# A change to a kernel

A Trainium2 kernel in raw Bass for eight cores. Each change is traced through the code before it is run; then its result is given, and at the end why.

## The inputs

From the reference program:

~~~python
kernel_name = 'mk_seq_postln_d1_jaxref_r8_28b925'
_drawn_inputs = setup_inputs
def setup_inputs(seed: int=0):
    np.random.seed(seed)
    _w = jnp.asarray
    def _L0_attn_setup():
        import math
        import jax, jax.numpy as jnp
        import numpy as np
        B, T, C, H = (8, 128, 128, 16)
        HD = C // H
        key = jax.random.key(seed)
        ks = jax.random.split(key, 7)
        return {'x': jax.random.normal(ks[0], (B, T, C), dtype=jnp.float32), 'Wattn': jax.random.normal(ks[1], (C, 3 * C), dtype=jnp.float32) * 0.02, 'battn': jax.random.normal(ks[2], (3 * C,), dtype=jnp.float32) * 0.02, 'Wproj': jax.random.normal(ks[3], (C, C), dtype=jnp.float32) * 0.02, 'bproj': jax.random.normal(ks[4], (C,), dtype=jnp.float32) * 0.02, 'embk': jax.random.normal(ks[5], (T, HD), dtype=jnp.float32) * 0.02, 'embv': jax.random.normal(ks[6], (T, HD), dtype=jnp.float32) * 0.02}
    _L0_attn_in = _L0_attn_setup()
    def _L0_ffn_setup():
        import jax, jax.numpy as jnp
        import numpy as np
        B, S, H, I, E_ROUTED, TOP_K = (8, 256, 128, 256, 8, 2)
        def _expert(x, Wg, Wu, Wd):
            return jax.nn.silu(x @ Wg.T) * (x @ Wu.T) @ Wd.T
        key = jax.random.key(seed)
        ks = jax.random.split(key, 9)
        s = 0.02
        return {'x': jax.random.normal(ks[0], (B, S, H), dtype=jnp.float32), 'Wg_s': jax.random.normal(ks[1], (I, H), dtype=jnp.float32) * s, 'Wu_s': jax.random.normal(ks[2], (I, H), dtype=jnp.float32) * s, 'Wd_s': jax.random.normal(ks[3], (H, I), dtype=jnp.float32) * s, 'Wg': jax.random.normal(ks[4], (E_ROUTED, I, H), dtype=jnp.float32) * s, 'Wu': jax.random.normal(ks[5], (E_ROUTED, I, H), dtype=jnp.float32) * s, 'Wd': jax.random.normal(ks[6], (E_ROUTED, H, I), dtype=jnp.float32) * s, 'Wr': jax.random.normal(ks[7], (E_ROUTED, H), dtype=jnp.float32) * s, 'rb': jnp.zeros((E_ROUTED,), dtype=jnp.float32)}
    _L0_ffn_in = _L0_ffn_setup()
    _d = {'L0_attn_x': _L0_attn_in['x'], 'L0_attn_Wattn': _L0_attn_in['Wattn'], 'L0_attn_battn': _L0_attn_in['battn'], 'L0_attn_Wproj': _L0_attn_in['Wproj'], 'L0_attn_bproj': _L0_attn_in['bproj'], 'L0_attn_embk': _L0_attn_in['embk'], 'L0_attn_embv': _L0_attn_in['embv'], 'L0_ffn_Wg_s': _L0_ffn_in['Wg_s'], 'L0_ffn_Wu_s': _L0_ffn_in['Wu_s'], 'L0_ffn_Wd_s': _L0_ffn_in['Wd_s'], 'L0_ffn_Wg': _L0_ffn_in['Wg'], 'L0_ffn_Wu': _L0_ffn_in['Wu'], 'L0_ffn_Wd': _L0_ffn_in['Wd'], 'L0_ffn_Wr': _L0_ffn_in['Wr'], 'L0_ffn_rb': _L0_ffn_in['rb']}
    _x0 = _d['L0_attn_x']
    _d['L0_attn_x'] = jax.random.normal(jax.random.fold_in(jax.random.key(seed), 1), (16, 256, 128), dtype=_x0.dtype)
    del _x0
    return _d
def setup_inputs(seed=0):
    import zlib
    import numpy as np
    out = dict(_drawn_inputs(seed))
    spreads = {'L0_ffn_rb': (0.0, 0.8)}
    factors = {'L0_attn_Wattn': 7.242,
     'L0_attn_battn': 8.0,
     'L0_attn_Wproj': 6.179,
     'L0_attn_bproj': 2.747,
     'L0_attn_embk': 8.0,
     'L0_attn_embv': 8.0,
     'L0_ffn_Wg_s': 6.703,
     'L0_ffn_Wu_s': 6.509,
     'L0_ffn_Wd_s': 6.449,
     'L0_ffn_Wg': 8.0,
     'L0_ffn_Wu': 8.0,
     'L0_ffn_Wd': 8.0,
     'L0_ffn_Wr': 8.0}
    for name, (base, spread) in spreads.items():
        noise = np.random.default_rng([zlib.crc32(name.encode()), seed]).standard_normal(out[name].shape)
        drawn = base * np.exp(spread * noise) if base else spread * noise
        out[name] = jnp.asarray(drawn.astype(out[name].dtype))
    for name, factor in factors.items():
        out[name] = (out[name] * factor).astype(out[name].dtype)
    return out
~~~

## The kernel

This version passes the check below. Parts that the changes do not touch are left out, as marked.

~~~python
from contextlib import ExitStack
import concourse.bass as bass
from concourse import mybir
ALU = mybir.AluOpType
ACT = mybir.ActivationFunctionType
AX = mybir.AxisListType
F32 = mybir.dt.float32
F16 = mybir.dt.float16
BF16 = mybir.dt.bfloat16
I32 = mybir.dt.int32
CORES = 8
P = 128
EPS = 1e-5
H = 16
class LayerNorm:
    STEPS = 10
    ROOT_BITS = float(0x5f3759df - (1 << 22))
    def __init__(self, sb, name, rows):
        self.rows = rows
        self.stats = sb(name + "_stats", [P, rows, 6], F32)
        self.mean_var = sb(name + "_mean_var", [P, rows, 2], F32)
        work = sb(name + "_work", [P, 4, rows], F32)
        self.half, self.root, self.prod, self.square = (work[:, i, :] for i in range(4))
    def before(self, step):
        made = [self.rows, self.rows, 1, 1, 1, 1, 1, 2, 2, 1]
        return sum(made[:step])
    def count(self):
        return self.before(self.STEPS)
def layer_norm_step(nc, dve, chain, base, src, src_ready, w, step):
    if step > 1:
        dve.wait_ge(chain, base + w.before(step))
    if step == 0:
        for i in range(w.rows):
            dve.wait_ge(*src_ready(i))
            nc.vector.bn_stats(w.stats[:, i, :], src[:, i, :]).then_inc(chain, 1)
    elif step == 1:
        for i in range(w.rows):
            dve.wait_ge(chain, base + i + 1)
            nc.vector.bn_aggr(w.mean_var[:, i, :], w.stats[:, i, :]).then_inc(chain, 1)
    elif step == 2:
        nc.vector.tensor_scalar(w.half, w.mean_var[:, :, 1], EPS, 0.5, ALU.add, ALU.mult).then_inc(chain, 1)
    elif step == 3:
        nc.vector.tensor_scalar(w.root.bitcast(I32), w.half.bitcast(I32), -0.5, w.ROOT_BITS, ALU.mult,
                                ALU.add).then_inc(chain, 1)
    elif step == 4:
        nc.vector.tensor_tensor(w.prod, w.half, w.root, ALU.mult).then_inc(chain, 1)
    elif step == 5:
        nc.vector.tensor_tensor(w.square, w.prod, w.root, ALU.mult).then_inc(chain, 1)
# ... lines 49 to 55 left out
    elif step == 8:
        nc.vector.tensor_tensor(w.square, w.prod, w.root, ALU.mult).then_inc(chain, 1)
        nc.vector.tensor_scalar(w.half, w.root, -1.5 ** 3, None, ALU.mult).then_inc(chain, 1)
    elif step == 9:
        nc.vector.scalar_tensor_tensor(out=w.root, in0=w.square, scalar=-2.0 / 3.0, in1=w.half, op0=ALU.add,
                                       op1=ALU.mult).then_inc(chain, 1)
def layer_norm_apply(nc, dve, root_ready, value, dst, src, w, done):
    dve.wait_ge(root_ready, value)
    for i in range(w.rows):
        nc.vector.tensor_scalar(dst[:, i, :], src[:, i, :], w.mean_var[:, i, 0:1], w.root[:, i:i + 1], ALU.subtract,
                                ALU.mult).then_inc(done, 1)
def attention_and_experts(nc, x, first, Wkv, xT1, bv, Wp, bp, ekrows, evrows, Wup, Wdn, WrT, rb,
                          ident_in, masks_in, quad_mask_in, seld_in, causal_in, tri_in, out):
    B, T, C = x.shape
    D = C // H
    REL = T - P
    G = T // 8
    PAIRS = G // 2
    SCALE = 1.0 / float(D) ** 0.5
    QUADS = H // 4
    E1, I = Wup.shape[2], Wup.shape[3]
    E = E1 - 1
    TILES = B * T // P
    CH = T // P
    TOK = T
    UNITS = 2 * E1
    SUMS = E1 * CH
    RANK = 5
    LAG, KEPT = 4, 10
    HELD = 5
    FLUSH = 1
    assert B == 2 and C == P and T == 2 * P and D == 8 and I == 2 * P
    ctx = ExitStack()
    with ctx:
        def sem(name):
            return ctx.enter_context(nc.semaphore(name))
        def sb(name, shape, dt):
            return ctx.enter_context(nc.sbuf_tensor(name, shape, dt))
# ... lines 94 to 108 left out
        rden = [sb(f"rden{n}", [P, T], F32) for n in range(B)]
        yT2 = [sb(f"yT2_{n}", [P, T], F32) for n in range(B)]
        xpb = [sb(f"xpb{n}", [P, 2, C], F32) for n in range(B)]
        ln = [LayerNorm(sb, f"ln{n}", CH) for n in range(B)]
        ln2 = [LayerNorm(sb, f"ln2_{c}", CH) for c in range(B)]
        eps_col = sb("eps_col", [P, 1], F32)
        std = sb("std", [P, CH], F32)
# ... lines 116 to 138 left out
        ESW = T + 8
# ... lines 140 to 148 left out
        q_quad = quads[:, 0:QUADS * G * 32].rearrange("p (q g c) -> p q g c", q=QUADS, g=G)
        q_spread, k_spread = (quads[:, at:at + QUADS * T].rearrange("p (q t) -> p q t", q=QUADS)
                              for at in (QUADS * G * 32, QUADS * (G * 32 + T)))
        q2rep = [sb("q2rep0", [P, H, T // 2], F16), sb("q2rep1", [P, H, T], F16)]
        q2 = [sb(f"q2_{m}", [P, G, P], F16) for m in range(B)]
# ... lines 154 to 156 left out
        WB = [P * (g // (G // 2) + 1) for g in range(G)]
        PB = [sum(WB[:g]) for g in range(G)]
# ... lines 159 to 161 left out
        z1 = sb("z1", [P, H // 4, T], F32)
        z2 = sb("z2", [P, H, 2 * 4, 8], F32)
        S = [ctx.enter_context(nc.psum_tensor(f"S{i}", [P, 512], F32)) for i in range(4)]
        TB = [ctx.enter_context(nc.psum_tensor(f"TB{i}", [P, 512], F32)) for i in range(3)]
        XB = ctx.enter_context(nc.psum_tensor("XB", [P, 512], F32))
# ... lines 167 to 170 left out
        hid = [by_unit[:, TOK * i:TOK * (i + 1)] for i in range(4 + HELD, 4 + 2 * HELD)]
        hidh, hidl = ([quads[:, TOK * i:TOK * (i + 1)] for i in range(at, at + KEPT)] for at in (0, KEPT))
        SEL = TB + [XB]
        GU, DB = TB + S[0:2], S[2:4]
        rows = XB[:, 0:2 * C].rearrange("p (i c) -> p i c", i=2)
        LG = XB[:, T:T + TILES * E]
        qd = [nc.dram_tensor(f"qd{m}", [2, D, H, (T // 2, T)[m]], F16, kind="Internal").ap() for m in range(B)]
        qk_by_channel = [nc.dram_tensor(f"{name}_by_channel", [2, P, T], F16, kind="Internal").ap() for name in "qk"]
        y1d = [nc.dram_tensor(f"y1d{n}", [H // 4, P, T], F32, kind="Internal").ap() for n in range(B)]
        rdend = [nc.dram_tensor(f"rdend{n}", [H, T], F32, kind="Internal").ap() for n in range(B)]
        Z2_ROW = H * 2 * 4 * 8
        Y2_BLOCK = 32 * Z2_ROW + 4 * 8
        y2d = [nc.dram_tensor(f"y2d{n}", [4, Y2_BLOCK], F32, kind="Internal").ap() for n in range(B)]
        def by_channel(n):
            src = y1d[n][0, 0, 0:1]
            return bass.AP(tensor=src.tensor, offset=src.offset, ap=[[T, D], [32 * T, H], [1, T]])
        def own_windows(n, a, half):
            src = y2d[n][2 * a, 4 * 8 * half:4 * 8 * half + 1]
            return bass.AP(tensor=src.tensor, offset=src.offset, ap=[[2 * 4 * 8, D * H], [D * Z2_ROW + 8, 8], [1, 8]])
        def by_window(y):
            return y[:, :].rearrange("p (w a j) -> p a w j", a=2, j=8)
        def turned_windows(y):
            return y[:, :].rearrange("p (a w j) -> p a w j", a=2, j=8)
        xT_in = [sem("first_in"), sem("xT1_in")]
        xb_in = [sem("xb_in0"), sem("xb_in1")]
        wkv_in = sem("wkv_in")
        bv_in = sem("bv_in")
        bp_in = sem("bp_in")
        masks_ready = sem("masks_ready")
        quad_mask_ready = sem("quad_mask_ready")
        seld_ready = sem("seld_ready")
        causal_ready = sem("causal_ready")
        ident_ready = sem("ident_ready")
        ek_in = sem("ek_in")
# ... lines 205 to 247 left out
        y1_spill = [sem("y1_spill0"), sem("y1_spill1")]
        y2_spill = [[sem(f"y2_spill{n}_{a}") for a in range(2)] for n in range(B)]
        sums_ready = sem("sums_ready")
        sums_out = sem("sums_out")
        rden_spill = [sem("rden_spill0"), sem("rden_spill1")]
        y1_back = [sem("y1_back0"), sem("y1_back1")]
        y2_back = [sem("y2_back0"), sem("y2_back1")]
        ln_chain = sem("ln_chain")
        residual_done = sem("residual_done")
# ... lines 257 to 285 left out
        ORDER = [15, 14, 13, 12, 11, 10, 1, 0, 9, 8, 3, 2, 7, 6, 5, 4]
        assert sorted(ORDER) == list(range(PAIRS))
        def bank(o, n):
            return S[(o + 2 * n) % 4]
        GROUPS = [(28, 1), (28, 0), (24, 1), (24, 0), (20, 1), (20, 0), (0, 0), (16, 1), (16, 0), (4, 0), (12, 0),
                  (8, 0)]
        SLOT = [[4, 5, 6, 7, 8, 9, 10, 11, 12, 13, None, None], [3, 4, 5, 6, 8, 9, 10, 11, 12, 13, None, None]]
        NG = len(GROUPS)
        PT1_LAST = 7
        BY_DVE = [[2, 4, 7, 9], [1, 3, 4, 5, 7, 9, 10]]
        BY_ACT = [[i for i in range(NG) if i not in by_dve] for by_dve in BY_DVE]
        Y_ORDER = list(range(4))
        Y_ACT = Y_ORDER[0::2]
        Y_DVE = Y_ORDER[1::2]
        GP = G // 4
        PIECES = [3, 2, 0, 1]
        PIECE_AT = [0, 4, 6, 12]
        def count(g, gs):
            return sum(1 for j in gs if j <= g)
        def y_bank(i, n):
            if i < 2:
                return bank(i, n)
            return bank(2 + i % 2, n) if n else TB[i % 2]
        def y_ready_wait(eng, n, i):
            eng.wait_ge(y_ready, n * len(Y_ORDER) + Y_ORDER.index(i) + 1)
        def y_out_wait(eng, n, i):
            if i in Y_ACT:
                eng.wait_ge(y_out_a, n * len(Y_ACT) + Y_ACT.index(i) + 1)
            else:
                eng.wait_ge(y_out_v, n * len(Y_DVE) + Y_DVE.index(i) + 1)
        def group_out_wait(eng, n, g):
            done, by = (tr_out_a, BY_ACT) if g in BY_ACT[n] else (tr_out_v, BY_DVE)
            eng.wait_ge(done, sum(map(len, by[:n])) + count(g, by[n]))
        def spare_unit(n):
            return {B * E1 - 3: B * UNITS - HELD, B * E1 - 2: B * UNITS - HELD + 1}.get(n)
        def down_bank(n):
            spare = spare_unit(n)
            return DB[n % 2] if spare is None else GU[spare % HELD]
        def by_head(part, g0, groups):
            return (qbd[:, part, g0:g0 + groups, :].rearrange("p g (h t) -> p g h t", h=H),
                    qs[0][:, part, 8 * g0:8 * (g0 + groups)].rearrange("p (g t) -> p g t", t=8).unsqueeze(2)
                    .broadcast_to([P, groups, H, 8]),
                    masks[:, 0, :].rearrange("p (h t) -> p h t", h=H).unsqueeze(1).broadcast_to([P, groups, H, 8]))
        def by_token(m, p):
            return (q2[m][:, p * GP:p * GP + GP, :].rearrange("p g (h t) -> p g h t", h=H),
                    q2rep[m][:, :, 8 * p * GP:8 * (p + 1) * GP].rearrange("p h (g t) -> p g h t", t=8),
                    masks[:, 1, :].rearrange("p (h t) -> p h t", h=H).unsqueeze(1).broadcast_to([P, GP, H, 8]))
        def by_quad_head(quad):
            return (q_quad[:, quad, :, :].rearrange("p g (h t) -> p g h t", t=8),
                    q_spread[:, quad, :].rearrange("p (g t) -> p g t", t=8).unsqueeze(2).broadcast_to([P, G, 4, 8]),
                    quad_mask[:, :].rearrange("p (h t) -> p h t", t=8).unsqueeze(1).broadcast_to([P, G, 4, 8]))
        def normalise(ops, eng, n):
            eng.wait_ge(y1_back[n], 32)
            eng.wait_ge(y2_back[n], 4 * 16)
            ops.tensor_tensor(turned_windows(yT2[n]), by_window(yT1[n]), turned_windows(yT2[n]),
                              ALU.add).then_inc(ysum_done[n], 1)
            eng.wait_ge(ysum_done[n], 1)
            ops.tensor_tensor(by_window(yT1[n]), turned_windows(yT2[n]), by_window(rden[n]),
                              ALU.mult).then_inc(yT_done[n], 1)
        block = ctx.enter_context(nc.Block())
        @block.sync
        def _(sp):
            def spill_q(m):
                sp.wait_ge(qlo_done, m + 1)
                for a in range(2):
                    sp.dma_start(qd[m][a].rearrange("d h t -> h d t"),
                                 qs[m][:, a, 0:qd[m].shape[3]]).then_inc(q_spill[m], 16)
            def spread_q(m):
                sp.wait_ge(q_spill[m], 32)
                src = qd[m].rearrange("a d h t -> (a d) (h t)")
                sp.dma_start(q2rep[m][:, :, :].rearrange("p h t -> p (h t)"),
                             src.unsqueeze(1).broadcast_to([2 * D, 8, src.shape[1]])).then_inc(q2rep_in[m], 16)
            def spill_quads(i, part_done, src, spilled):
                sp.wait_ge(*part_done)
                sp.dma_start(qk_by_channel[i].rearrange("a c t -> c a t"), src[:, :, :]).then_inc(spilled, 16)
            def spread_quads(i, parts, dst, spilled, landed):
                sp.wait_ge(spilled, 16)
                for part, a in enumerate(parts):
                    sp.dma_start(dst[32 * part:32 * part + 32, :, :],
                                 qk_by_channel[i][a].rearrange("(q c) t -> c q t", q=QUADS)).then_inc(landed, 16)
            def spill_y1(n):
                y_out_wait(sp, n, 0)
                y_out_wait(sp, n, 1)
                sp.dma_start(y1d[n].rearrange("j p t -> p j t"), z1[:, :, :]).then_inc(y1_spill[n], 16)
            def back_y1(n):
                sp.wait_ge(y1_spill[n], 16)
                sp.dma_start(yT1[n][:, :], by_channel(n)).then_inc(y1_back[n], 16)
            def spill_rden(n):
                sp.wait_ge(sums_out, n + 1)
                sp.dma_start(rdend[n].rearrange("h (g t) -> g h t", t=8),
                             sums_turned[n][:, :].rearrange("g (h t) -> g h t", t=8)).then_inc(rden_spill[n], 16)
            def spread_rden(n):
                sp.wait_ge(rden_spill[n], 16)
                sp.dma_start(rden[n][:, :], rdend[n].unsqueeze(0).broadcast_to([D, H, T])).then_inc(y1_back[n], 16)
            def spill_y2(n):
                y_out_wait(sp, n, 2)
                y_out_wait(sp, n, 3)
                for quad in range(4):
                    at = slice(32 * quad, 32 * quad + 32)
                    sp.dma_start(y2d[n][quad, 0:32 * Z2_ROW].rearrange("(p f) -> p f", p=32),
                                 z2[at, :, :, :].rearrange("p h w j -> p (h w j)")).then_inc(y2_spill[n][quad // 2], 16)
            def back_y2(n):
                for a in range(2):
                    sp.wait_ge(y2_spill[n][a], 32)
                    for half in range(2):
                        at = P * a + T // 4 * half
                        sp.dma_start(yT2[n][:, at:at + T // 4].rearrange("p (w j) -> p w j", j=8),
                                     own_windows(n, a, half)).then_inc(y2_back[n], 16)
            def load_xb(n):
                sp.dma_start(xb[n][:, :, :], x[n].rearrange("(i p) c -> p i c", p=P)).then_inc(xb_in[n], 16)
            sp.dma_start(first_in[:, :], first).then_inc(xT_in[0], 16)
            sp.dma_start(masks[:, :, :].rearrange("p a s -> p (a s)"), masks_in).then_inc(masks_ready, 16)
            sp.dma_start(wkv[:, :], Wkv).then_inc(wkv_in, 16)
            sp.dma_start(ek32[:, :], ekrows).then_inc(ek_in, 16)
            sp.dma_start(seld[:, :], seld_in).then_inc(seld_ready, 16)
            sp.dma_start(xTb[1][:, :], xT1).then_inc(xT_in[1], 16)
            sp.dma_start(causal_sel[:, :], causal_in).then_inc(causal_ready, 16)
            sp.dma_start(bv_bc[:, :], bv.partition_broadcast(P)).then_inc(bv_in, 16)
            sp.dma_start(ident[:, :], ident_in).then_inc(ident_ready, 16)
            spill_q(0)
            spread_q(0)
            sp.dma_start(quad_mask[:, :], quad_mask_in).then_inc(quad_mask_ready, 16)
            spill_quads(0, (qlo_done, 2), qs[1], q_quad_spill)
# ... lines 409 to 439 left out
        def _(pool):
# ... lines 441 to 445 left out
            def residual(n):
                pool.wait_ge(xb_in[n], 16)
                nc.gpsimd.tensor_tensor(xpb[n][:, :, :], xb[n][:, :, :],
                                        bp_bc[:, :].unsqueeze(1).broadcast_to([P, 2, C]), ALU.add).then_inc(xpb_done, 1)
            def split_weights(i, hi, lo):
                pool.wait_ge(w32_in[i], 16)
                nc.gpsimd.tensor_copy(hi, w32[:, i % 2, :]).then_inc(w_hi_done, 1)
                pool.wait_ge(w_hi_done, i + 1)
                nc.gpsimd.tensor_tensor(lo, w32[:, i % 2, :], hi, ALU.subtract).then_inc(w_lo_done, 1)
            def load_weights(i, src):
                if i >= 2:
                    pool.wait_ge(w_lo_done, i - 1)
                pool.dma_start(w32[:, i % 2, :], src).then_inc(w32_in[i], 16)
            pool.wait_ge(k_spread_in, 4 * 16)
            pool.wait_ge(q2rep_in[1], 16)
            pool.wait_ge(ev_in, 16)
            for w in range(2):
                load_weights(w, Wup[:, w, :, :].rearrange("p e i -> p (e i)"))
            pool.wait_ge(bp_in, 16)
            residual(0)
            pool.wait_ge(q2_done, 2 + len(PIECES))
            split_weights(0, wuph[:, 0, :, :].rearrange("p e i -> p (e i)"),
                          wupl[:, 0, :, :].rearrange("p e i -> p (e i)"))
            pool.wait_ge(router_in, 3 * 16)
            nc.gpsimd.tensor_copy(wrh[:, :], wr32[:, :]).then_inc(wr_done, 1)
            residual(1)
            pool.wait_ge(wr_done, 1)
            nc.gpsimd.tensor_tensor(wrl[:, :], wr32[:, :], wrh[:, :], ALU.subtract).then_inc(wr_done, 1)
            split_weights(1, wuph[:, 1, :, :].rearrange("p e i -> p (e i)"),
                          wupl[:, 1, :, :].rearrange("p e i -> p (e i)"))
            pool.wait_ge(y2_back[0], 4 * 16)
            load_weights(2, Wdn.rearrange("p e a c -> p (e a c)"))
            pool.wait_ge(x1_done, 2)
            split_weights(2, wdnh[:, :, :, :].rearrange("p e a c -> p (e a c)"),
                          wdnl[:, :, :, :].rearrange("p e a c -> p (e a c)"))
            def low(n):
                pool.wait_ge(hi_done, n + 1)
                nc.gpsimd.tensor_tensor(hidl[n % KEPT][:, :], hid[n % HELD][:, :], hidh[n % KEPT][:, :],
                                        ALU.subtract).then_inc(lo_done, 1)
            for n in range(B * UNITS):
                low(n)
                if n == 2 * PROJECT_AT - 4:
                    normalise(nc.gpsimd, pool, 1)
        @block.tensor
        def _(pe):
            def keep_warm(times):
                for _ in range(times):
                    nc.tensor.matmul(TB[2][:, 0:P], warm[:, :], warm[:, :], start=True, stop=True)
            def project_q(m, bank_):
                pe.wait_ge(xT_in[m], 16)
                nc.tensor.matmul(bank_, wq, xTb[m][:, :], start=True, stop=True).then_inc(q_ready, 1)
            def project_k(m, bank_):
                pe.wait_ge(wk_scaled, 1)
                nc.tensor.matmul(bank_, wk, xTb[m][:, :], start=True, stop=True).then_inc(k_ready, 1)
            def project_v(m, bank_):
                for i in range(2):
                    last = nc.tensor.matmul(bank_[:, C * i:C * i + C], xTb[m][:, P * i:P * i + P], wv, start=True,
                                            stop=True)
                last.then_inc(v_ready, 1)
            def select(s):
                g = G - 4 * (s + 1)
                if s == 3:
                    pe.wait_ge(qlo_done, 2)
                    pe.wait_ge(klo_done, 2)
                for a in range(2):
                    pe.wait_ge((qbdh_v, qbdl_v)[a], min(s, 2) + 1)
                    last = nc.tensor.matmul(SEL[s][64 * a:64 * a + 64, :], seld[:, :],
                                            qbd[:, a, g:g + 4, :].rearrange("p g c -> p (g c)"),
                                            start=True, stop=True, tile_position=(0, 64 * a))
                last.then_inc(sel_ready, 1)
            def by_head_wait(n, o):
                if n == 0 and o in PIECE_AT[2:]:
                    pe.wait_ge(qbdh_v, PIECE_AT.index(o) + 2)
                    pe.wait_ge(qbdl_v, PIECE_AT.index(o) + 2)
                elif n and o == 0:
                    pe.wait_ge(quad_v, QUADS)
                    pe.wait_ge(k_spread_in, 4 * 16)
            def by_token_wait(n, o):
                if n == 0 and o in (0, 2, 4, 8):
                    pe.wait_ge(sel_done, (0, 2, 4, 8).index(o) + 1)
                if o in PIECE_AT:
                    i = PIECE_AT.index(o)
                    if n or i >= 2:
                        pe.wait_ge(q2_done, 2 + i + 1 if n else i - 1)
            def scores(n, o):
# ... lines 531 to 553 left out
                else:
                    for a in range(2):
                        for quad in range(QUADS):
                            at = slice(32 * quad, 32 * quad + 32)
                            nc.tensor.matmul(bank(o, n)[at, 256 * a:256 * a + W2], q_quad[:, quad, 2 * j + a, :],
                                             k_spread[:, quad, 0:W2], start=(a == 0), stop=False,
                                             skip_group_check=True, tile_position=(0, 32 * quad))
                if n == 0 and o == 0:
                    select(1)
# ... lines 563 to 575 left out
            def turn(n, i):
# ... lines 577 to 585 left out
                for j in range(4):
                    at = PB[g0 + j] + P * blk
                    last = nc.tensor.transpose(TB[i % 3][:, P * j:P * j + P], prob[:, at:at + P], ident[:, :])
                last.then_inc(tr_ready, 1)
            def content(n, i, blk):
# ... lines 591 to 593 left out
                else:
                    group_out_wait(pe, n, BY_ACT[n][-1])
                    group_out_wait(pe, n, BY_DVE[n][-1])
                src = (pt1 if blk else pt0)[:, :].rearrange("p (g h t) -> p g h t", h=H, t=8)
                for jj in range(2):
                    for hq in range(4):
                        h = 4 * (2 * i + jj) + hq
                        o = bank(i, n)[32 * hq:32 * hq + 32, T * jj + P * blk:T * jj + T]
                        last = nc.tensor.matmul(o, v1[n][:, blk, h, :], src[:, :, h, :],
                                                start=(jj == 0 and blk == 1), stop=(blk == 0),
                                                skip_group_check=True, tile_position=(0, 32 * hq))
                if blk == 0:
                    last.then_inc(y_ready, 1)
            def relative(n, i):
# ... lines 608 to 613 left out
                for jj in range(4):
                    j = 4 * (i - 2) + jj
                    tiles = [(a, u, slice(4 * u, 4 * u + 4), 64 * a + 32 * u) for a in range(2) for u in range(2)]
                    for a, u, w, at in tiles:
                        lhs = evw[:, 1, 15 - 8 * a - j, w, :].rearrange("p r d -> p (r d)")
                        nc.tensor.matmul(y_bank(i, n)[at:at + 32, P * jj:P * jj + P], lhs, early[:, 0:3:2, w, a, :, j],
                                         start=(jj == 0), stop=False, skip_group_check=True, tile_position=(0, at))
                    for a, u, w, at in tiles:
# ... lines 622 to 625 left out
            def turn_sums(n):
                pe.wait_ge(rden_done, n + 1)
                nc.tensor.transpose(TB[2][0:G, 0:P], sums[n][:, :], ident[:, :]).then_inc(sums_ready, 1)
            def project_out(n):
                if n == 0:
                    pe.wait_ge(v_done, 2)
                else:
                    pe.wait_ge(xl_done, n)
                    pe.wait_ge(logit_done, n)
                pe.wait_ge(wp_in, 16)
                pe.wait_ge(yT_done[n], 1)
                for i in range(2):
                    last = nc.tensor.matmul(XB[:, C * i:C * i + C], yT1[n][:, P * i:P * i + P], wp[:, :], start=(i == 0),
                                            stop=True, skip_group_check=True)
                last.then_inc(proj_ready, 1)
            def turn_rows(n):
                pe.wait_ge(x1_done, 2 * n + 2)
                for i in range(2):
                    last = nc.tensor.transpose(XB[:, P * i:P * i + P], acc[n][:, i, :], ident[:, :])
                last.then_inc(xturn_ready, 1)
            def router(c):
                pe.wait_ge(xl_done, c + 1)
                pe.wait_ge(wr_done, 2)
                for t in range(c * CH, c * CH + CH):
                    o = LG[:, E * t:E * t + E]
                    xh, xl = xTh[:, P * t:P * t + P], xTl[:, P * t:P * t + P]
                    nc.tensor.matmul(o, xh, wrh[:, :], start=(t == c * CH), stop=False, skip_group_check=True)
                    nc.tensor.matmul(o, xh, wrl[:, :], start=False, stop=False, skip_group_check=True)
                    end = nc.tensor.matmul(o, xl, wrh[:, :], start=False, stop=True, skip_group_check=True)
                end.then_inc(logit_ready, 1)
# ... lines 656 to 712 left out
            def up(c, u):
                e, half = u // 2, u % 2
                n = c * UNITS + u
                if u == 0:
# ... lines 717 to 724 left out
                for w in range(2):
                    b = GU[n % HELD][:, w * TOK:w * TOK + TOK]
                    wh, wl = (t[:, w, e, P * half:P * half + P] for t in (wuph, wupl))
                    nc.tensor.matmul(b, wh, xh, start=(w == 0), stop=False, skip_group_check=True)
                    nc.tensor.matmul(b, wh, xl, start=False, stop=False, skip_group_check=True)
                    end = nc.tensor.matmul(b, wl, xh, start=False, stop=True, skip_group_check=True)
                end.then_inc(up_ready, 1)
            def down(n):
# ... lines 733 to 740 left out
                e = n % E1
                for half in range(2):
                    pe.wait_ge(hi_done, 2 * n + half + 1)
                    pe.wait_ge(lo_done, 2 * n + half + 1)
                    for i in range(CH):
                        hh, hl = (t[(2 * n + half) % KEPT][:, P * i:P * i + P] for t in (hidh, hidl))
                        o = down_bank(n)[:, P * i:P * i + P]
                        nc.tensor.matmul(o, hh, wdnh[:, e, half, :], start=(half == 0 and i == 0), stop=False,
                                         skip_group_check=True)
                        nc.tensor.matmul(o, hh, wdnl[:, e, half, :], start=False, stop=False, skip_group_check=True)
                        end = nc.tensor.matmul(o, hl, wdnh[:, e, half, :], start=False, stop=(half == 1),
                                               skip_group_check=True)
                end.then_inc(down_ready, 1)
# ... lines 754 to 770 left out
        def _(act):
            def bias_q(m):
                act.wait_ge(q_ready, m + 1)
                if m:
                    act.wait_ge(k_ready, m + 1)
                nc.scalar.activation(qs[m][:, 0, :], XB[:, 0:T], ACT.Identity, bias=bqk_col[:, 0:1]).then_inc(qhi_done, 1)
            def bias_k(m, kb):
                act.wait_ge(k_ready, m + 1)
                nc.scalar.activation(ks[m][:, 0, :], kb, ACT.Identity, bias=bks_col[:, 0:1]).then_inc(khi_done, 1)
            def exps(n, o):
                j = ORDER[o]
                act.wait_ge(max_done, n * PAIRS + o + 1)
                if n and o in (0, 12):
                    act.wait_ge(tr_ready, n * NG - (2 if o == 0 else 0))
                W2 = 16 * (j + 1)
                for a in range(2):
                    g = 2 * j + a
                    last = nc.scalar.activation(prob[:, PB[g]:PB[g] + W2], bank(o, n)[:, 256 * a:256 * a + W2],
                                                ACT.Exp, bias=nmax[:, g:g + 1], accum_out=sums[n][:, g:g + 1])
                last.then_inc(exp_done, 1)
            def turned(n, i):
                g0, blk = GROUPS[i]
                act.wait_ge(tr_ready, n * NG + i + 1)
                dst = pt1[:, P * (g0 - G // 2):P * (g0 - G // 2) + 512] if blk else pt0[:, P * g0:P * g0 + 512]
                nc.scalar.activation(dst, TB[i % 3][:, :], ACT.Copy).then_inc(tr_out_a, 1)
            def take_y(n, i):
                y_ready_wait(act, n, i)
                if i == 0:
                    if n:
                        act.wait_ge(y1_spill[n - 1], 16)
                    nc.scalar.activation(z1[:, 0:2, :], bank(0, n)[:, :], ACT.Copy).then_inc(y_out_a, 1)
                else:
                    if n:
                        for half in range(2):
                            act.wait_ge(y2_spill[n - 1][half], 32)
                    j0 = 4 * (i - 2)
                    nc.scalar.activation(z2[:, :, :, j0:j0 + 4].rearrange("p h w j -> p j w h"),
                                         y_bank(i, n)[:, :].rearrange("p (j w h) -> p j w h", j=4, w=8),
                                         ACT.Copy).then_inc(y_out_a, 1)
            def take_sums(n):
                act.wait_ge(sums_ready, n + 1)
                nc.scalar.activation(sums_turned[n][:, :], TB[2][0:G, 0:P], ACT.Copy).then_inc(sums_out, 1)
            def rows_hi(n):
                act.wait_ge(xturn_ready, n + 1)
                nc.scalar.activation(xTh[:, n * T:n * T + T], XB[:, 0:T], ACT.Copy).then_inc(xh_done, 1)
            def gates(c):
                act.wait_ge(logit_done, c + 1)
                nc.scalar.activation(half_turn[:, c * CH:c * CH + CH, :], logit[:, c * CH:c * CH + CH, :], ACT.Tanh,
                                     scale=0.5).then_inc(half_turned, 1)
                act.wait_ge(half_turned, c + 1)
                nc.scalar.activation(gate[:, c * CH:c * CH + CH, :], half_turn[:, c * CH:c * CH + CH, :], ACT.Copy,
                                     scale=0.5, bias=0.5).then_inc(gate_done, 1)
            act.wait_ge(nmax_ready, 1)
            nc.scalar.activation(nmax[:, 0:1], nmax[:, 0:1], ACT.Exp)
            act.wait_ge(xT_in[0], 16)
            bias_q(0)
            act.wait_ge(bks_ready, 1)
            bias_k(0, S[3][:, 0:T])
            bias_q(1)
            bias_k(1, XB[:, T:2 * T])
            act.wait_ge(prob_zeroed, 4)
            for n in range(B):
                for o in range(2 * n, PAIRS):
# ... lines 834 to 843 left out
                else:
                    act.wait_ge(eps_ready, 1)
                    nc.scalar.activation(silu_warm[:, :], eps_col[:, :], ACT.Silu)
                take_y(n, 0)
# ... lines 848 to 851 left out
            def silu(n):
                act.wait_ge(up_ready, n + 1)
                if n >= HELD:
                    act.wait_ge(hid_done, n - HELD + 1)
                nc.scalar.activation(sg[n % HELD][:, :], GU[n % HELD][:, 0:TOK], ACT.Silu).then_inc(silu_done, 1)
            def hidden_hi(n):
                act.wait_ge(hid_done, n + 1)
                if n >= KEPT:
                    act.wait_ge(down_ready, (n - KEPT) // 2 + 1)
                nc.scalar.activation(hidh[n % KEPT][:, :], hid[n % HELD][:, :], ACT.Copy).then_inc(hi_done, 1)
            for c in range(B):
# ... lines 863 to 870 left out
                hidden_hi((c + 1) * UNITS - 1)
            act.wait_ge(eps_ready, 1)
            nc.scalar.activation(root_warm[:, :], eps_col[:, :], ACT.Sqrt)
            act.wait_ge(ln2_chain, ln2[0].count() + ln2[1].before(2))
            nc.scalar.activation(std[:, :], ln2[1].mean_var[:, :, 1], ACT.Sqrt, bias=eps_col[:, 0:1]).then_inc(std_done, 1)
        @block.vector
        def _(dve):
            def split_lo(to, hi, bank_, bias, done):
                nc.vector.scalar_tensor_tensor(out=to, in0=bank_, scalar=bias, in1=hi, op0=ALU.add,
                                               op1=ALU.subtract).then_inc(done, 1)
            def split_q_lo(m):
                dve.wait_ge(qhi_done, m + 1)
                if m:
                    dve.wait_ge(khi_done, m + 1)
                split_lo(qs[m][:, 1, :], qs[m][:, 0, :], XB[:, 0:T], bqk_col[:, 0:1], qlo_done)
            def split_k_lo(m, kb):
                dve.wait_ge(khi_done, m + 1)
                split_lo(ks[m][:, 1, :], ks[m][:, 0, :], kb, bks_col[:, 0:1], klo_done)
            def take_v(m, vb):
                dve.wait_ge(v_ready, m + 1)
                nc.vector.tensor_tensor(v1[m][:, :, :, 0:D],
                                        vb[:, 0:2 * C].rearrange("p (b h d) -> p b h d", b=2, h=H),
                                        bv_bc[:, :].rearrange("p (h d) -> p h d", h=H).unsqueeze(1)
                                        .broadcast_to([P, 2, H, D]), ALU.add).then_inc(v_done, 1)
            def q_by_head(g0, groups):
                nc.vector.tensor_tensor(*by_head(0, g0, groups), ALU.mult).then_inc(qbdh_v, 1)
                if g0 == G - 4:
                    dve.wait_ge(qlo_done, 1)
                nc.vector.tensor_tensor(*by_head(1, g0, groups), ALU.mult).then_inc(qbdl_v, 1)
            def quads(first_quad):
                dve.wait_ge(q_spread_in, 4 * 16)
                dve.wait_ge(quad_mask_ready, 16)
                for quad in range(first_quad, first_quad + 2):
                    nc.vector.tensor_tensor(*by_quad_head(quad), ALU.mult).then_inc(quad_v, 1)
            def q_by_token(m, p):
                dve.wait_ge(q2rep_in[m], 16)
                nc.vector.tensor_tensor(*by_token(m, p), ALU.mult).then_inc(q2_done, 1)
            def take_selected(s):
                g = G - 4 * (s + 1)
                dve.wait_ge(sel_ready, s + 1)
                nc.vector.tensor_tensor(q2[0][:, g:g + 4, :], SEL[s][:, :].rearrange("p (g c) -> p g c", g=4),
                                        masks[:, 1, :].unsqueeze(1).broadcast_to([P, 4, P]), ALU.mult).then_inc(sel_done, 1)
            def maxima(n, o):
                j = ORDER[o]
                W2 = 16 * (j + 1)
                dve.wait_ge(score_ready, n * PAIRS + o + 1)
                nc.vector.tensor_reduce(nmax[:, 2 * j:2 * j + 2],
                                        bank(o, n)[:, :].rearrange("p (a w) -> p a w", a=2)[:, :, 0:W2],
                                        AX.X, ALU.max, negate=True).then_inc(max_done, 1)
            def turned(n, i):
                g0, blk = GROUPS[i]
                dve.wait_ge(tr_ready, n * NG + i + 1)
                dst = pt1[:, P * (g0 - G // 2):P * (g0 - G // 2) + 512] if blk else pt0[:, P * g0:P * g0 + 512]
                nc.vector.tensor_copy(dst, TB[i % 3][:, :]).then_inc(tr_out_v, 1)
            def take_y(n, i):
                y_ready_wait(dve, n, i)
                if i == 1:
                    if n:
                        dve.wait_ge(y1_spill[n - 1], 16)
                    nc.vector.tensor_copy(z1[:, 2:4, :], bank(1, n)[:, :].rearrange("p (j t) -> p j t", j=2)).then_inc(y_out_v, 1)
                else:
                    if n:
                        for half in range(2):
                            dve.wait_ge(y2_spill[n - 1][half], 32)
                    j0 = 4 * (i - 2)
                    nc.vector.tensor_copy(z2[:, :, :, j0:j0 + 4].rearrange("p h w j -> p j w h"),
                                          y_bank(i, n)[:, :].rearrange("p (j w h) -> p j w h", j=4, w=8)).then_inc(y_out_v, 1)
            def invert(n):
                dve.wait_ge(exp_done, (n + 1) * PAIRS)
                nc.vector.reciprocal(sums[n][:, :], sums[n][:, :]).then_inc(rden_done, 1)
            def first_norm_step(n, step):
                if step == 0:
                    dve.wait_ge(proj_ready, n + 1)
                    dve.wait_ge(xpb_done, n + 1)
                    nc.vector.tensor_tensor(xpb[n][:, :, :], rows, xpb[n][:, :, :], ALU.add).then_inc(residual_done, 1)
                elif step <= LayerNorm.STEPS:
                    layer_norm_step(nc, dve, ln_chain, n * ln[0].count(), xpb[n], lambda i: (residual_done, n + 1), ln[n],
                                    step - 1)
                else:
                    layer_norm_apply(nc, dve, ln_chain, (n + 1) * ln[0].count(), acc[n], xpb[n], ln[n], x1_done)
            def rows_lo(n):
                dve.wait_ge(xh_done, n + 1)
                nc.vector.tensor_tensor(xTl[:, n * T:n * T + T], XB[:, 0:T], xTh[:, n * T:n * T + T],
                                        ALU.subtract).then_inc(xl_done, 1)
            def add_bias(c):
                dve.wait_ge(logit_ready, c + 1)
                nc.vector.tensor_tensor(logit[:, c * CH:c * CH + CH, :],
                                        LG[:, E * CH * c:E * CH * (c + 1)].rearrange("p (t e) -> p t e", e=E),
                                        rb_bc[:, :].unsqueeze(1).broadcast_to([P, CH, E]), ALU.add).then_inc(logit_done, 1)
# ... lines 960 to 985 left out
            for o in range(PAIRS):
# ... lines 987 to 1002 left out
                for i in BY_DVE[0]:
                    if SLOT[0][i] == o:
                        turned(0, i)
            invert(0)
            maxima(1, 0)
            q_by_token(1, PIECES[1])
            maxima(1, 1)
            take_v(1, XB)
            q_by_token(1, PIECES[2])
            q_by_token(1, PIECES[3])
            take_y(0, 1)
            for o in range(2, PAIRS):
                maxima(1, o)
                if o == 2:
                    take_y(0, 3)
                for i in BY_DVE[1]:
                    if SLOT[1][i] == o:
                        turned(1, i)
            for i in BY_DVE[1]:
                if SLOT[1][i] is None:
                    turned(1, i)
            invert(1)
            normalise(nc.vector, dve, 0)
            for step in range(LayerNorm.STEPS + 2):
                first_norm_step(0, step)
            take_y(1, 1)
            rows_lo(0)
            take_y(1, 3)
            def hidden(n):
                dve.wait_ge(silu_done, n + 1)
                if n >= HELD:
                    dve.wait_ge(lo_done, n - HELD + 1)
                nc.vector.tensor_tensor(hid[n % HELD][:, :], sg[n % HELD][:, :], GU[n % HELD][:, TOK:2 * TOK],
                                        ALU.mult).then_inc(hid_done, 1)
            def add(n):
                c, e = n // E1, n % E1
                dve.wait_ge(down_ready, n + 1)
                if e == 0:
                    dve.wait_ge(rank_chain, (c + 1) * RANK)
                    dve.wait_ge(ones_done, 2)
                    dve.wait_ge(x1_done, 2 * c + 2)
# ... lines 1044 to 1049 left out
            def rank_step(c, step):
                mine = gate[:, c * CH:c * CH + CH, :].unsqueeze(3).broadcast_to([P, CH, E, E])
                other = gate[:, c * CH:c * CH + CH, :].unsqueeze(2).broadcast_to([P, CH, E, E])
                if step == 0:
                    dve.wait_ge(gate_done, c + 1)
                    nc.vector.tensor_tensor(gt, other, mine, ALU.is_gt).then_inc(rank_chain, 1)
                elif step == 1:
                    nc.vector.tensor_tensor(eq, other, mine, ALU.is_equal).then_inc(rank_chain, 1)
                elif step == 2:
                    dve.wait_ge(rank_chain, c * RANK + 2)
                    nc.vector.tensor_tensor(eq, eq, tri[:, :, :].unsqueeze(1).broadcast_to([P, CH, E, E]),
                                            ALU.mult).then_inc(rank_chain, 1)
                elif step == 3:
                    dve.wait_ge(rank_chain, c * RANK + 3)
                    nc.vector.tensor_reduce(rank[:, :, :], ahead[:, :, :, :, :].rearrange("p t e k f -> p t e (k f)"), AX.X,
                                            ALU.add).then_inc(rank_chain, 1)
                elif step == 4:
                    dve.wait_ge(rank_chain, c * RANK + 4)
                    nc.vector.scalar_tensor_tensor(out=weight[c][:, :, 1:E1], in0=rank[:, :, :], scalar=1.5,
                                                   in1=gate[:, c * CH:c * CH + CH, :], op0=ALU.is_lt,
                                                   op1=ALU.mult).then_inc(rank_chain, 1)
            def finish_step(c, step):
                if step < LayerNorm.STEPS:
                    layer_norm_step(nc, dve, ln2_chain, c * ln2[0].count(), acc[c],
                                    lambda i: (acc_done, (c + 1) * SUMS - CH + i + 1), ln2[c], step)
                else:
                    layer_norm_apply(nc, dve, ln2_chain, (c + 1) * ln2[0].count(), res[c], acc[c], ln2[c], fin_done)
            def between(n, slot):
                c, e = n // E1, n % E1
                at = 3 * e + slot
                if at == 1:
                    add_bias(c)
                if 4 <= at < 4 + RANK:
                    rank_step(c, at - 4)
                if c == 0:
                    first = at - (3 * PROJECT_AT + 2)
                    if 0 <= first < 6:
                        for step in range(2 * first, min(2 * first + 2, LayerNorm.STEPS + 2)):
                            first_norm_step(1, step)
                    if at == 3 * TURN_AT:
                        rows_lo(1)
                if c == 1:
                    first = at - (3 * (LAG - 1) + 1)
                    if 0 <= first <= LayerNorm.STEPS:
                        finish_step(0, first)
            for c in range(B):
                for e in range(E1):
                    n = c * E1 + e
                    hidden(2 * n)
                    between(n, 0)
                    if n >= LAG and not c * E1 <= n < c * (E1 + FLUSH):
                        add(n - LAG)
                    between(n, 1)
# ... lines 1103 to 1111 left out
PROJECT_AT, TURN_AT = 5, 8
def build_program(inputs):
    nc = bass.Bass("TRN2", target_bir_lowering=False)
    args = {name: nc.dram_tensor(f"in_{name}", shape, mybir.dt.from_np(dtype), kind="ExternalInput").ap()
            for name, (shape, dtype) in inputs.items()}
    out = nc.dram_tensor("out_0", inputs["x"][0], F32, kind="ExternalOutput").ap()
    attention_and_experts(nc, *args.values(), out)
    return nc
def kernel(L0_attn_x, L0_attn_Wattn, L0_attn_battn, L0_attn_Wproj, L0_attn_bproj, L0_attn_embk,
           L0_attn_embv, L0_ffn_Wg_s, L0_ffn_Wu_s, L0_ffn_Wd_s, L0_ffn_Wg, L0_ffn_Wu, L0_ffn_Wd,
# ... lines 1122 to 1127 left out
    B, T, C = x.shape
    mine = B // CORES
    E = L0_ffn_Wr.shape[0]
# ... lines 1131 to 1134 left out
    ekrows = np.tile(f(L0_attn_embk)[dist, p[:64, None] // 8], (2, 1))
# ... lines 1136 to 1163 left out
    for core in range(CORES):
        rows = x[core * mine:(core + 1) * mine]
        per_core.append({"x": f(rows), "first": f(np.concatenate([rows[0].T] + queries, 1)), "Wkv": shared["Wkv"],
                         "xT1": f(rows[1].T), **{name: a for name, a in shared.items() if name != "Wkv"}})
    nc = build_program({name: (a.shape, a.dtype) for name, a in per_core[0].items()})
    r = run_bass_kernel_spmd(nc, [{f"in_{name}": a for name, a in arrays.items()} for arrays in per_core],
                             core_ids=list(range(CORES)))
    return np.concatenate([r.results[core]["out_0"] for core in range(CORES)], 0)
~~~

## The check

Each version is built for the chip and then run in the instruction-level simulator with its race detector on. The run must end, and the outputs must be finite and agree with the reference within bounds. A version can fail by a data race, a semaphore race, a deadlock, NaN or inf, wrong values, a read of memory that it has not written, or a refusal by the build. The simulator fills memory that was never written with NaN and refuses most reads of bytes that still belong to an earlier tile.

## Change 1, to the kernel above

~~~diff
--- before.py
+++ after.py
@@ -184,9 +184,10 @@
         def by_channel(n):
             src = y1d[n][0, 0, 0:1]
             return bass.AP(tensor=src.tensor, offset=src.offset, ap=[[T, D], [32 * T, H], [1, T]])
-        def own_windows(n, a, half):
-            src = y2d[n][2 * a, 4 * 8 * half:4 * 8 * half + 1]
-            return bass.AP(tensor=src.tensor, offset=src.offset, ap=[[2 * 4 * 8, D * H], [D * Z2_ROW + 8, 8], [1, 8]])
+        def own_windows(n, a):
+            src = y2d[n][2 * a, 0:1]
+            return bass.AP(tensor=src.tensor, offset=src.offset,
+                           ap=[[2 * 4 * 8, D * H], [4 * 8, 2], [D * Z2_ROW + 8, 8], [1, 8]])
         def by_window(y):
             return y[:, :].rearrange("p (w a j) -> p a w j", a=2, j=8)
         def turned_windows(y):
@@ -336,7 +337,7 @@
                     quad_mask[:, :].rearrange("p (h t) -> p h t", t=8).unsqueeze(1).broadcast_to([P, G, 4, 8]))
         def normalise(ops, eng, n):
             eng.wait_ge(y1_back[n], 32)
-            eng.wait_ge(y2_back[n], 4 * 16)
+            eng.wait_ge(y2_back[n], 2 * 16)
             ops.tensor_tensor(turned_windows(yT2[n]), by_window(yT1[n]), turned_windows(yT2[n]),
                               ALU.add).then_inc(ysum_done[n], 1)
             eng.wait_ge(ysum_done[n], 1)
@@ -380,17 +381,15 @@
             def spill_y2(n):
                 y_out_wait(sp, n, 2)
                 y_out_wait(sp, n, 3)
-                for quad in range(4):
-                    at = slice(32 * quad, 32 * quad + 32)
-                    sp.dma_start(y2d[n][quad, 0:32 * Z2_ROW].rearrange("(p f) -> p f", p=32),
-                                 z2[at, :, :, :].rearrange("p h w j -> p (h w j)")).then_inc(y2_spill[n][quad // 2], 16)
+                for a in range(2):
+                    at = slice(64 * a, 64 * a + 64)
+                    sp.dma_start(y2d[n][2 * a:2 * a + 2, 0:32 * Z2_ROW].rearrange("q (p f) -> q p f", p=32),
+                                 z2[at, :, :, :].rearrange("p h w j -> p (h w j)")).then_inc(y2_spill[n][a], 16)
             def back_y2(n):
                 for a in range(2):
-                    sp.wait_ge(y2_spill[n][a], 32)
-                    for half in range(2):
-                        at = P * a + T // 4 * half
-                        sp.dma_start(yT2[n][:, at:at + T // 4].rearrange("p (w j) -> p w j", j=8),
-                                     own_windows(n, a, half)).then_inc(y2_back[n], 16)
+                    sp.wait_ge(y2_spill[n][a], 16)
+                    sp.dma_start(yT2[n][:, P * a:P * a + P].rearrange("p (s w j) -> p s w j", s=2, j=8),
+                                 own_windows(n, a)).then_inc(y2_back[n], 16)
             def load_xb(n):
                 sp.dma_start(xb[n][:, :, :], x[n].rearrange("(i p) c -> p i c", p=P)).then_inc(xb_in[n], 16)
             sp.dma_start(first_in[:, :], first).then_inc(xT_in[0], 16)
@@ -802,7 +801,7 @@
                 else:
                     if n:
                         for half in range(2):
-                            act.wait_ge(y2_spill[n - 1][half], 32)
+                            act.wait_ge(y2_spill[n - 1][half], 16)
                     j0 = 4 * (i - 2)
                     nc.scalar.activation(z2[:, :, :, j0:j0 + 4].rearrange("p h w j -> p j w h"),
                                          y_bank(i, n)[:, :].rearrange("p (j w h) -> p j w h", j=4, w=8),
@@ -931,7 +930,7 @@
                 else:
                     if n:
                         for half in range(2):
-                            dve.wait_ge(y2_spill[n - 1][half], 32)
+                            dve.wait_ge(y2_spill[n - 1][half], 16)
                     j0 = 4 * (i - 2)
                     nc.vector.tensor_copy(z2[:, :, :, j0:j0 + 4].rearrange("p h w j -> p j w h"),
                                           y_bank(i, n)[:, :].rearrange("p (j w h) -> p j w h", j=4, w=8)).then_inc(y_out_v, 1)
~~~

### Trace

1. The hunks in order.
   - `own_windows(n, a)`: drops `half`. The DRAM pattern on `y2d[n]` becomes [64,128],[32,2],[D*Z2_ROW+8,8],[1,8].
   - `normalise`: the wait on `y2_back[n]` goes from 64 to 32.
   - `spill_y2`: four DMAs of 32 partitions of `z2` become two of 64. `y2_spill[n][a]` gets 16 instead of 32.
   - `back_y2`: waits for 16 on `y2_spill[n][a]`. Two DMAs of 128 columns into `yT2[n]` replace four of 64, so `y2_back[n]` gets 16 per `a`.
   - ScalarE `take_y` and VectorE `take_y`: waits on `y2_spill[n - 1][half]` go from 32 to 16.

2. Does the new source pattern address the same elements? Z2_ROW = 16*2*4*8 = 1024, Y2_BLOCK = 32*1024+32 = 32800, and the step over w is 8*1024+8 = 8200.
   - First trip, a=0, p=0, s=0, w=0: offset 0. With s=1 it is 32, which is the old `half`=1 start `4 * 8 * half`.
   - Middle, w=3, p=127, s=1, j=7: 24600+8128+32+7 = 32767, the last data element of the first block, before its 32-element pad.
   - w=4, p=0: 32800, which is exactly the start of the next block.
   - Last, w=7: 57400+8128+32+7 = 65567, the last data element of block two (32800+32767), inside 65600.
   - The pad is therefore never read, and a=1 starts at block 2 with the same spans. The values are those of the old pattern.

3. Does the destination agree? `yT2[n][:, P * a:P * a + P]` seen as (s w j) puts s at a step of 64, w at 8 and j at 1. The old `at = P * a + T // 4 * half` also used 64 per half. Both sides count 128*2*8*8 elements. The runs are 8 floats, so one DMA has 128*16 = 2048 runs. Spread over 16 engines that is 128 each, far below the Trainium skill's 65,535 descriptor limit in "DMA: Bandwidth & Descriptors". The partitions come from dim 0 of `yT2`, as the SBUF rule asks.

4. The source now has four dimensions with no adjacent pair that merges: 32*2 is not a whole step, and 8200 is not a multiple that joins with 32. Is that refused? Every DMA in the printed code has at most three, but the printed lines state no limit and the Trainium skill does not say one for a plain copy. This remains a small open risk and supports no finding.

5. Does `spill_y2` write the same bytes? For a=0, `at` is 0..63 and the destination is `y2d[n][0:2, 0:32768]` as (q, p, f) = 2 x 32 x 1024. Partition 0 goes to block 0 row 0, partition 31 to block 0 row 31, and partition 32 to block 1 row 0. For a=1, partitions 64..127 go to blocks 2 and 3. The old loop put quad k at partitions 32k into block k, which is the same layout. The shapes (2,32,1024) and (64,1024) differ in rank, but the unchanged `spill_q` also pairs (h,d,t) with (p,t) and builds, and the element counts are equal.

6. Spill waits: each `y2_spill[n][a]` has one DMA adding 16. `back_y2` waits for 16, so all of blocks 2a and 2a+1 have landed before `own_windows(n, a)` reads them. The Trainium skill says that the full 16 means all data has landed. The two `take_y` waits of 16 for both halves cover all 128 partitions of `z2` before the second sequence overwrites it. That write-after-read is ordered by the same count.

7. Now every reader of `y2_back`. The increments come from `back_y2(n)` alone in the printed lines: a=0 adds 16 and a=1 adds 16, so the final value is 32 per `n`. Previously the four DMAs gave 64.
   - `normalise(nc.vector, dve, 0)`: waits for `y2_back[0]` >= 32, met when both DMAs have landed.
   - `normalise(nc.gpsimd, pool, 1)`: waits for `y2_back[1]` >= 32, a value that the two DMAs of n=1 can supply.
   - A third reader sits in the Pool block, between `split_weights(1, ...)` and `load_weights(2, ...)`: `pool.wait_ge(y2_back[0], 4 * 16)`. No hunk touches it, so it still asks for 64.

8. Could `y2_back[0]` still reach 64? The calls of `back_y2` are in left-out lines 409 to 439, which the diff does not alter. A second call of `back_y2(0)` would have given 128 in the passing code for a single `z2` result, with nothing in the printed code to want it. The semaphore belongs to this array: `y2_back = [sem("y2_back0"), sem("y2_back1")]`. With one call per sequence the value goes 0, 16, 32 and stays there. The wait for 64 cannot be met on any schedule.

9. What hangs behind it? GpSimd issues its stream in order, so `load_weights(2, Wdn...)` is never issued. `w32_in[2]` stays 0, `split_weights(2, ...)` does not run, and `wdnh` and `wdnl` are not written. No `low(n)` follows, so `lo_done` stays 0. On TensorE, `down(0)` reaches `pe.wait_ge(lo_done, 1)` and stops. `down_ready` stays 0, so VectorE's `add(0)` stops at `down_ready` >= 1. VectorE's `hidden(5)` would also ask for `lo_done` >= 1 because HELD = 5. The final layer norm needs those sums, so no output is finished. `normalise(nc.gpsimd, pool, 1)` is behind the same wait too, so `yT_done[1]` never rises and `project_out(1)` cannot run.

10. Is any earlier failure met? The scores and turns before this point are touched by no hunk, and the first spill and back use counts that agree in steps 6 and 7. `normalise(0)` still sees both halves of `yT2[0]`. No unordered access was found in the rewritten DMAs. Parts of scores, turn, content, relative, down, add, layer_norm_step and kernel are left out, and nothing here rests on them.

11. Weighing: the layout rewrite is sound, and the four-dimensional source is a mere possibility of a refusal. The stale `pool.wait_ge(y2_back[0], 4 * 16)` against a final count of 32 is certain on every schedule and stops Pool, then TensorE and VectorE. The forecast is a deadlock.

Verdict before the run: it deadlocks (chance of passing: 2 in 100).

### Result

The version deadlocked.

~~~text
DeadlockException: Deadlock detected!
simulate(): machine quiescent with 5 timeline(s) still parked — deadlock:
  Core 0: PL is stuck at I-156 (EventSemaphore, just before kernel.py:457): y2_back0 (Sem172) is 32 and must be >= 64. Everything found on this core that adds to it has run; SP I-104 (DMACopy, kernel.py:391) is the last in program order.
  Core 0: PE is stuck at I-1190 (EventSemaphore, just before kernel.py:747): w_lo_done (Sem127) is 2 and must be >= 3. PL I-163 (TensorTensor, kernel.py:453) would add 1, but comes 7 instructions after I-156, where PL is stuck.
  Core 0: DVE is stuck at I-2326 (EventSemaphore, just before kernel.py:1034): hidl_done (Sem197) is 0 and must be >= 1. PL I-165 (TensorTensor, kernel.py:482) would add 1, but comes 9 instructions after I-156, where PL is stuck; 35 more instructions would add to it.
  Core 0: ACT is stuck at I-1909 (EventSemaphore, just before kernel.py:860): hid_done (Sem195) is 5 and must be >= 6. DVE I-2327 (TensorTensor, kernel.py:1034) would add 1, but comes 1 instruction after I-2326, where DVE is stuck; 30 more instructions would add to it.
  Core 0: SP is stuck at I-122 (EventSemaphore, just before kernel.py:436): fin_done (Sem205) is 0 and must be >= 2. DVE I-2542 (TensorScalarPtr, kernel.py:65) would add 1, but comes 216 instructions after I-2326, where DVE is stuck; 3 more instructions would add to it.
~~~

## Trying a fix

Steps 7 to 9 found this fault. Pool is stuck at I-156 with y2_back0 at 32 and 64 demanded: the untouched `pool.wait_ge(y2_back[0], 4 * 16)` against two DMAs of 16. The PE, DVE, ACT and SP rows wait behind it. The repair must ask for 32 there.

~~~diff
--- before.py
+++ after.py
@@ -473,5 +473,5 @@
             split_weights(1, wuph[:, 1, :, :].rearrange("p e i -> p (e i)"),
                           wupl[:, 1, :, :].rearrange("p e i -> p (e i)"))
-            pool.wait_ge(y2_back[0], 4 * 16)
+            pool.wait_ge(y2_back[0], 2 * 16)
             load_weights(2, Wdn.rearrange("p e a c -> p (e a c)"))
             pool.wait_ge(x1_done, 2)
~~~

With 2 * 16 the Pool wait asks for exactly what the two DMAs of `back_y2(0)` add, and the run showed that value, 32, was reached. No other printed wait on `y2_back` or `y2_spill` keeps an old count. The four-dimensional source was built and simulated past, so a refusal is unlikely. What remains is a race or wrong value later in the run that the stall hid, such as in the second sequence; the recounted layouts speak against it. Chance of passing: 93 in 100.

The patched version passed the check.

The run confirms the cause and the patch, though the patched version was not run on a chip. It cures the fault: Pool asks for 32, what the two merged DMAs add. It adds no order and gives up no part of the change; the four larger DMAs of each sequence stay. The second sequence, which the forecast left open, passed too. The printed lines show no other wait to mend.

## Why change 1 failed

A wait above the sum of all increments that can reach it is never met; that comes from the code's arithmetic and the message. In the original kernel the Pool line was sound, because four DMAs added 64.

The new count is not merely low enough to pass: it is the full count of both DMAs, which the Trainium skill ("DMA: Bandwidth & Descriptors") requires before data counts as landed. A chip would hang too (not run); the skill page on debugging hangs lists unsatisfiable semaphore waits as a cause.

The trace in hindsight. The forecast was right, by the true cause. Steps 7 and 8 decided it.

Step 4 is false in "no adjacent pair that merges": [64,128] and [32,2] do merge, since 32 * 2 = 64, giving [32,256]. Its doubt about refusal is settled: the failing version built and ran, and the patched version keeps the pattern and passed.

Step 9 is false twice. "reaches `pe.wait_ge(lo_done, 1)` and stops": PE parked on `w_lo_done` >= 3, a wait not among the printed lines of `down`. "VectorE's `add(0)` stops": with LAG = 4 it comes in trip n = 4, while `hidden(5)` likely belongs to trip n = 2 (its call is left out), and there DVE parked first.

Step 8 rested on left-out calls of `back_y2`; the value in the message agrees with one call for sequence 0.

Step 10 is false in "nothing here rests on them": it lists `down` among the parts left out, and step 9's claim about where `down(0)` stops rested on those lines.

To carry over. When the number of DMAs that feed one semaphore changes, or what each adds, recount its final total and compare it with every wait on that semaphore on every engine, including waits in blocks the change does not touch.
